# Issue of the attention-probability block exchange through DRAM: splitting its quadrant writes over two DMA queues, with a deferred half in some iterations

A Trainium2 kernel in Tile, reviewed for correctness before it was run.

## The reference

~~~python
import numpy as np
import jax
import jax.numpy as jnp
def _softmax(x, axis=-1):
    return jax.nn.softmax(x, axis=axis)
def _gelu(x):
    return jax.nn.gelu(x, approximate=True)
def _silu(x):
    return jax.nn.silu(x)
def _sigmoid(x):
    return jax.nn.sigmoid(x)
def _layernorm(x, axis=-1, eps=1e-05):
    m = jnp.mean(x, axis=axis, keepdims=True)
    v = jnp.var(x, axis=axis, keepdims=True)
    return (x - m) / jnp.sqrt(v + eps)
def _scatter_add(tgt, idx, src, axis=0):
    return tgt.at[idx].add(src)
def _segment_sum(src, seg, n):
    return jax.ops.segment_sum(src, seg, n)
kernel_name = 'mk_adaln_ffn_d2_seqx_r8_d34ab4'
def setup_inputs(seed: int=0):
    np.random.seed(seed)
    _w = jnp.asarray
    def _rec_inputs():
        import jax
        import jax.numpy as jnp
        _rk = jax.random.key(seed)
        x = -0.000125 + 0.9999 * jax.random.normal(jax.random.fold_in(_rk, 1), (8, 128, 512), jnp.float32)
        _lenS = 128 - jax.random.randint(jax.random.fold_in(_rk, 7), (8,), 0, max(1, 128 // 4) + 1, jnp.int32)
        _lenS2 = 128 - jax.random.randint(jax.random.fold_in(_rk, 8), (8,), 0, max(1, 128 // 4) + 1, jnp.int32)
        itok_B_3_7 = jax.random.randint(jax.random.fold_in(_rk, 11), (8,), 3, 8, jnp.int32)
        itok_Bx16_0_63 = jax.random.randint(jax.random.fold_in(_rk, 12), (8, 16), 0, 64, jnp.int32)
        itok_B_207_1644 = jax.random.randint(jax.random.fold_in(_rk, 13), (8,), 207, 1645, jnp.int32)
        return (x, itok_B_3_7, itok_Bx16_0_63, itok_B_207_1644)
    x, itok_B_3_7, itok_Bx16_0_63, itok_B_207_1644 = _rec_inputs()
    def _L0_cond_setup():
        import jax, jax.numpy as jnp
        import numpy as np
        MAX_LORAS, OUT, IN = (8, 512, 512)
        B, S = (4, 256)
        key = jax.random.key(seed)
        k1, k2, k3 = jax.random.split(key, 3)
        x = jax.random.normal(k1, (B, S, IN), dtype=jnp.float32)
        weight = jax.random.normal(k2, (MAX_LORAS, OUT, IN), dtype=jnp.float32) * 0.02
        adapter_ids = jax.random.randint(k3, (B,), 0, MAX_LORAS, dtype=jnp.int32)
        return {'x': x, 'weight': weight, 'adapter_ids': adapter_ids}
    _L0_cond_all = _L0_cond_setup()
    _L0_cond_in = {k: v for k, v in _L0_cond_all.items() if k in ('weight',)}
    del _L0_cond_all
    def _L0_ffn_setup():
        import jax, jax.numpy as jnp
        import numpy as np
        B, S, D_IN, D_OUT = (2, 256, 512, 512)
        E, K, R = (8, 2, 16)
        SCALING = 32.0 / 16.0
        key = jax.random.key(seed)
        ks = jax.random.split(key, 6)
        x = jax.random.normal(ks[0], (B, S, D_IN), dtype=jnp.float32)
        gate_w = jax.random.normal(ks[1], (E, D_IN), dtype=jnp.float32) * 0.02
        base_w = jax.random.normal(ks[2], (D_OUT, D_IN), dtype=jnp.float32) * 0.02
        base_b = jax.random.normal(ks[3], (D_OUT,), dtype=jnp.float32) * 0.02
        lora_A = jax.random.normal(ks[4], (E, R, D_IN), dtype=jnp.float32) * 0.02
        lora_B = jax.random.normal(ks[5], (E, D_OUT, R), dtype=jnp.float32) * 0.02
        return {'x': x, 'gate_w': gate_w, 'base_w': base_w, 'base_b': base_b, 'lora_A': lora_A, 'lora_B': lora_B}
    _L0_ffn_all = _L0_ffn_setup()
    _L0_ffn_in = {k: v for k, v in _L0_ffn_all.items() if k in ('gate_w', 'base_w', 'base_b', 'lora_A', 'lora_B')}
    del _L0_ffn_all
    def _L1_cond_setup():
        import jax, jax.numpy as jnp
        import numpy as np
        B, S, HID = (4, 128, 512)
        D, HQ, HK = (128, 32, 8)
        PAGES, PSIZE, NPP = (64, 32, 16)
        THETA = 10000.0
        EPS = 1e-06
        SCALE = 1.0 / float(np.sqrt(D))
        def _rmsnorm(t, w):
            var = jnp.mean(t * t, axis=-1, keepdims=True)
            return t * jax.lax.rsqrt(var + EPS) * w
        def _rope(t, pos):
            inv_freq = 1.0 / THETA ** (jnp.arange(0, D, 2, dtype=jnp.float32) / D)
            freqs = pos[..., None].astype(jnp.float32) * inv_freq
            cos = jnp.cos(freqs)[:, :, None, :]
            sin = jnp.sin(freqs)[:, :, None, :]
            t1, t2 = (t[..., :D // 2], t[..., D // 2:])
            return jnp.concatenate([t1 * cos - t2 * sin, t2 * cos + t1 * sin], axis=-1)
        key = jax.random.key(seed)
        ks = jax.random.split(key, 10)
        x = jax.random.normal(ks[0], (B, S, HID), jnp.float32)
        Wq = jax.random.normal(ks[1], (HQ * D, HID), jnp.float32) * 0.02
        Wk = jax.random.normal(ks[2], (HK * D, HID), jnp.float32) * 0.02
        Wv = jax.random.normal(ks[3], (HK * D, HID), jnp.float32) * 0.02
        Wo = jax.random.normal(ks[4], (HID, HQ * D), jnp.float32) * 0.02
        q_norm_w = jax.random.uniform(ks[5], (D,), jnp.float32)
        k_norm_w = jax.random.uniform(ks[6], (D,), jnp.float32)
        k_cache = jax.random.normal(ks[7], (PAGES, PSIZE, HK, D), jnp.float32)
        v_cache = jax.random.normal(ks[8], (PAGES, PSIZE, HK, D), jnp.float32)
        block_table = jnp.arange(B * NPP, dtype=jnp.int32).reshape(B, NPP)
        cache_seqlens = jax.random.randint(ks[9], (B,), 0, 475).astype(jnp.int32)
        return dict(x=x, Wq=Wq, Wk=Wk, Wv=Wv, Wo=Wo, q_norm_w=q_norm_w, k_norm_w=k_norm_w, k_cache=k_cache, v_cache=v_cache, block_table=block_table, cache_seqlens=cache_seqlens)
    _L1_cond_all = _L1_cond_setup()
    _L1_cond_in = {k: v for k, v in _L1_cond_all.items() if k in ('Wq', 'Wk', 'Wv', 'Wo', 'q_norm_w', 'k_norm_w', 'k_cache', 'v_cache')}
    del _L1_cond_all
    def _L1_ffn_setup():
        import jax, jax.numpy as jnp
        import numpy as np
        IN_F = 512
        OUT_F = 512
        RANK = 8
        NUM_EXPERTS = 64
        TOP_K = 16
        ROUTER_DIM = 16
        ALPHA = 32
        SCALING = ALPHA / TOP_K
        BOTTLENECK = NUM_EXPERTS * RANK
        key = jax.random.key(seed)
        ks = jax.random.split(key, 5)
        x = jax.random.normal(ks[0], (4, 512, IN_F), dtype=jnp.float32)
        bound_a = float(np.sqrt(6.0 / IN_F))
        A_w = jax.random.uniform(ks[1], (BOTTLENECK, IN_F), jnp.float32, -bound_a, bound_a)
        B_w = jax.random.normal(ks[2], (OUT_F, BOTTLENECK), dtype=jnp.float32) * 0.02
        Wq_w = jax.random.normal(ks[3], (ROUTER_DIM, IN_F), dtype=jnp.float32) * 0.02
        keys = jax.random.normal(ks[4], (NUM_EXPERTS, ROUTER_DIM), dtype=jnp.float32) * 0.01
        return {'x': x, 'A_w': A_w, 'B_w': B_w, 'Wq_w': Wq_w, 'keys': keys}
    _L1_ffn_all = _L1_ffn_setup()
    _L1_ffn_in = {k: v for k, v in _L1_ffn_all.items() if k in ('A_w', 'B_w', 'Wq_w', 'keys')}
    del _L1_ffn_all
    return {'x': x, 'itok_B_3_7': itok_B_3_7, 'itok_Bx16_0_63': itok_Bx16_0_63, 'itok_B_207_1644': itok_B_207_1644, 'L0_cond_weight': _L0_cond_in['weight'], 'L0_ffn_gate_w': _L0_ffn_in['gate_w'], 'L0_ffn_base_w': _L0_ffn_in['base_w'], 'L0_ffn_base_b': _L0_ffn_in['base_b'], 'L0_ffn_lora_A': _L0_ffn_in['lora_A'], 'L0_ffn_lora_B': _L0_ffn_in['lora_B'], 'L1_cond_Wq': _L1_cond_in['Wq'], 'L1_cond_Wk': _L1_cond_in['Wk'], 'L1_cond_Wv': _L1_cond_in['Wv'], 'L1_cond_Wo': _L1_cond_in['Wo'], 'L1_cond_q_norm_w': _L1_cond_in['q_norm_w'], 'L1_cond_k_norm_w': _L1_cond_in['k_norm_w'], 'L1_cond_k_cache': _L1_cond_in['k_cache'], 'L1_cond_v_cache': _L1_cond_in['v_cache'], 'L1_ffn_A_w': _L1_ffn_in['A_w'], 'L1_ffn_B_w': _L1_ffn_in['B_w'], 'L1_ffn_Wq_w': _L1_ffn_in['Wq_w'], 'L1_ffn_keys': _L1_ffn_in['keys']}
def reference(x, itok_B_3_7, itok_Bx16_0_63, itok_B_207_1644, L0_cond_weight, L0_ffn_gate_w, L0_ffn_base_w, L0_ffn_base_b, L0_ffn_lora_A, L0_ffn_lora_B, L1_cond_Wq, L1_cond_Wk, L1_cond_Wv, L1_cond_Wo, L1_cond_q_norm_w, L1_cond_k_norm_w, L1_cond_k_cache, L1_cond_v_cache, L1_ffn_A_w, L1_ffn_B_w, L1_ffn_Wq_w, L1_ffn_keys):
    import jax
    import jax.numpy as jnp
    def _L0_cond_ref(x, weight, adapter_ids):
        import jax, jax.numpy as jnp
        import numpy as np
        MAX_LORAS, OUT, IN = (8, 512, 512)
        B, S = (4, 256)
        w = weight[adapter_ids]
        return jnp.einsum('bsi,boi->bso', x, w)
    def _L0_ffn_ref(x, gate_w, base_w, base_b, lora_A, lora_B):
        import jax, jax.numpy as jnp
        import numpy as np
        B, S, D_IN, D_OUT = (2, 256, 512, 512)
        E, K, R = (8, 2, 16)
        SCALING = 32.0 / 16.0
        gate_logits = jnp.einsum('bsd,ed->bse', x, gate_w)
        weights, selected = jax.lax.top_k(gate_logits, K)
        weights = jax.nn.softmax(weights.astype(jnp.float32), axis=2).astype(x.dtype)
        result = jnp.einsum('bsd,od->bso', x, base_w) + base_b
        w_full = jnp.sum(jax.nn.one_hot(selected, E, dtype=x.dtype) * weights[..., None], axis=2)
        low = jnp.einsum('bsd,erd->ebsr', x, lora_A)
        lora_out = jnp.einsum('ebsr,eor,bse->bso', low, lora_B, w_full)
        result = result + SCALING * lora_out
        return result
    def _L1_cond_ref(x, Wq, Wk, Wv, Wo, q_norm_w, k_norm_w, k_cache, v_cache, block_table, cache_seqlens):
        import jax, jax.numpy as jnp
        import numpy as np
        B, S, HID = (4, 128, 512)
        D, HQ, HK = (128, 32, 8)
        PAGES, PSIZE, NPP = (64, 32, 16)
        THETA = 10000.0
        EPS = 1e-06
        SCALE = 1.0 / float(np.sqrt(D))
        def _rmsnorm(t, w):
            var = jnp.mean(t * t, axis=-1, keepdims=True)
            return t * jax.lax.rsqrt(var + EPS) * w
        def _rope(t, pos):
            inv_freq = 1.0 / THETA ** (jnp.arange(0, D, 2, dtype=jnp.float32) / D)
            freqs = pos[..., None].astype(jnp.float32) * inv_freq
            cos = jnp.cos(freqs)[:, :, None, :]
            sin = jnp.sin(freqs)[:, :, None, :]
            t1, t2 = (t[..., :D // 2], t[..., D // 2:])
            return jnp.concatenate([t1 * cos - t2 * sin, t2 * cos + t1 * sin], axis=-1)
        bsz, seqlen, _ = x.shape
        q = jnp.einsum('bsd,ed->bse', x, Wq).reshape(bsz, seqlen, HQ, D)
        k = jnp.einsum('bsd,ed->bse', x, Wk).reshape(bsz, seqlen, HK, D)
        v = jnp.einsum('bsd,ed->bse', x, Wv).reshape(bsz, seqlen, HK, D)
        q = _rmsnorm(q, q_norm_w)
        k = _rmsnorm(k, k_norm_w)
        pos = cache_seqlens[:, None] + jnp.arange(seqlen)[None, :]
        q = _rope(q, pos)
        k = _rope(k, pos)
        L = NPP * PSIZE
        kc = k_cache[block_table].reshape(bsz, L, HK, D)
        vc = v_cache[block_table].reshape(bsz, L, HK, D)
        k_all = jnp.concatenate([kc, k], axis=1)
        v_all = jnp.concatenate([vc, v], axis=1)
        valid_c = jnp.arange(L)[None, :] < cache_seqlens[:, None]
        valid = jnp.concatenate([valid_c, jnp.ones((bsz, seqlen), dtype=bool)], axis=1)
        rep = HQ // HK
        k_all = jnp.repeat(k_all, rep, axis=2)
        v_all = jnp.repeat(v_all, rep, axis=2)
        scores = jnp.einsum('bqhd,bkhd->bhqk', q, k_all) * SCALE
        scores = jnp.where(valid[:, None, None, :], scores, -1e+30)
        probs = jax.nn.softmax(scores, axis=-1)
        o = jnp.einsum('bhqk,bkhd->bqhd', probs, v_all)
        o = o.reshape(bsz, seqlen, HQ * D)
        return jnp.einsum('bse,de->bsd', o, Wo)
    def _L1_ffn_ref(x, A_w, B_w, Wq_w, keys):
        import jax, jax.numpy as jnp
        import numpy as np
        IN_F = 512
        OUT_F = 512
        RANK = 8
        NUM_EXPERTS = 64
        TOP_K = 16
        ROUTER_DIM = 16
        ALPHA = 32
        SCALING = ALPHA / TOP_K
        BOTTLENECK = NUM_EXPERTS * RANK
        q = jnp.einsum('bsd,rd->bsr', x, Wq_w)
        scores = jnp.einsum('bsr,er->bse', q, keys)
        top_vals, top_idx = jax.lax.top_k(scores, TOP_K)
        top_w = jax.nn.softmax(top_vals, axis=-1)
        gate = jnp.sum(jax.nn.one_hot(top_idx, NUM_EXPERTS, dtype=top_w.dtype) * top_w[..., None], axis=-2)
        z = jnp.einsum('bsd,nd->bsn', x, A_w)
        z = z.reshape(*z.shape[:-1], NUM_EXPERTS, RANK)
        z_gated = (z * gate[..., None]).reshape(*z.shape[:-2], BOTTLENECK)
        out = jnp.einsum('bsn,on->bso', z_gated, B_w) * SCALING
        return out
    x = x + _L0_ffn_ref(_L0_cond_ref(x, L0_cond_weight, itok_B_3_7), L0_ffn_gate_w, L0_ffn_base_w, L0_ffn_base_b, L0_ffn_lora_A, L0_ffn_lora_B)
    x = x + _L1_ffn_ref(_L1_cond_ref(x, L1_cond_Wq, L1_cond_Wk, L1_cond_Wv, L1_cond_Wo, L1_cond_q_norm_w, L1_cond_k_norm_w, L1_cond_k_cache, L1_cond_v_cache, itok_Bx16_0_63, itok_B_207_1644), L1_ffn_A_w, L1_ffn_B_w, L1_ffn_Wq_w, L1_ffn_keys)
    return x
_drawn_inputs = setup_inputs
def setup_inputs(seed=0):
    import zlib
    import numpy as np
    out = dict(_drawn_inputs(seed))
    spreads = {}
    factors = {'L0_ffn_gate_w': 2.886,
     'L0_ffn_base_b': 3.072,
     'L1_cond_Wq': 8.0,
     'L1_cond_Wk': 8.0,
     'L1_cond_Wv': 8.0,
     'L1_cond_Wo': 8.0,
     'L1_cond_q_norm_w': 8.0,
     'L1_cond_k_norm_w': 8.0,
     'L1_cond_k_cache': 8.0,
     'L1_cond_v_cache': 8.0,
     'L1_ffn_A_w': 8.0,
     'L1_ffn_B_w': 8.0,
     'L1_ffn_Wq_w': 8.0,
     'L1_ffn_keys': 8.0}
    for name, (base, spread) in spreads.items():
        noise = np.random.default_rng([zlib.crc32(name.encode()), seed]).standard_normal(out[name].shape)
        drawn = base * np.exp(spread * noise) if base else spread * noise
        out[name] = jnp.asarray(drawn.astype(out[name].dtype))
    for name, factor in factors.items():
        out[name] = (out[name] * factor).astype(out[name].dtype)
    return out
~~~

## The kernel before

This version passed the check below.

Parts that the change does not touch are left out, as marked.

~~~python
from contextlib import ExitStack
import concourse.bass as bass
import concourse.tile as tile
from concourse import mybir
from concourse.bass import ds
from concourse.masks import make_identity
from concourse._compat import with_exitstack
F32 = mybir.dt.float32
I32 = mybir.dt.int32
AF = mybir.ActivationFunctionType
ALU = mybir.AluOpType
AX = mybir.AxisListType
PSUM = bass.MemoryType.PSUM
P = 128
B = 8
S = 128
DM = 512
NC = DM // P
E0, K0, R0 = 8, 2, 16
SC0 = 2.0
D = 128
HKV, REP = 8, 4
NH = REP + 1
PAGES, PSIZE, NPP = 64, 32, 16
L = NPP * PSIZE
LC = L // P
NK = L + S
GH = 2
NQ = HKV // GH
HW = NH // 2 * D + D
QD = P // 32
PW = REP * (LC + 1) * 32
XW = PW + NH * 32
EPS = 1e-6
SCALE = D ** -0.5
E1, R1, RD = 64, 8, 16
SC1 = 2.0
WARM = 32
TINY = 2.0 ** -60
EXPONENT = 0x7F800000
BIG = 3.0e38
MASKED = 1.0e30
PI = 3.141592653589793
PI_LOW = 3.1415925
INV_2PI = 0.15915494309189535
ROUND = 12582912.0
# ... lines 47 to 75 left out
):
# ... lines 77 to 88 left out
    const = ctx.enter_context(tc.tile_pool(name="const", bufs=1))
    keep = ctx.enter_context(tc.tile_pool(name="keep", bufs=1))
    wp = ctx.enter_context(tc.tile_pool(name="wp", bufs=1))
    kvp = ctx.enter_context(tc.tile_pool(name="kvp", bufs=2))
    ids = const.tile([1, B], I32, name="ids")
    nc.sync.dma_start(out=ids, in_=lora_ids)
    pg = const.tile([1, B * NPP], I32, name="pg")
    vrow = const.tile([P, NQ, B * LC], I32, name="vrow")
    ident = const.tile([P, P], F32, name="ident")
    make_identity(nc, ident)
    half_pi = const.tile([P, 1], F32, name="half_pi")
    nc.gpsimd.memset(half_pi, PI / 2)
    mhalf = const.tile([P, NH], F32, name="mhalf")
    nc.gpsimd.memset(mhalf, -0.5)
    nw = const.tile([P, 2, D], F32, name="nw")
# ... lines 104 to 107 left out
    kidx = const.tile([P, NK], F32, name="kidx")
    nc.gpsimd.memset(kidx[:, L:], -BIG)
    lenf = const.tile([P, B], F32, name="lenf")
    up = const.tile([P, B], F32, name="up")
    down = const.tile([P, B], F32, name="down")
    eps = const.tile([P, B], F32, name="eps")
    cos = const.tile([P, B, D // 2], F32, name="cos")
    sin = const.tile([P, B, D // 2], F32, name="sin")
    xo = keep.tile([P, B // 2, 7, 2, S], F32, name="xo")
    yp = ctx.enter_context(tc.tile_pool(name="yp", bufs=3))
    dram = ctx.enter_context(tc.tile_pool(name="dram", bufs=1, space=bass.MemoryType.DRAM))
    y_d = [dram.tile([P, DM], F32, name=f"yd_{b}") for b in range(B)]
    x1_d = [dram.tile([P, DM], F32, name=f"x1d_{b}") for b in range(B)]
    ya_t = {}
    def load_y(st):
        t = yp.tile([P, DM], F32, tag="ya", name=f"ya_{st}")
        nc.sync.dma_start(out=t, in_=y_d[st % B])
        ya_t[st] = t
    wq_t, wo_t = {}, {}
# ... lines 127 to 145 left out
    def load_o(g, first=0, end=REP):
        if first == 0:
            wo_t[g] = wp.tile([P, REP, DM], F32, tag="wo", name=f"wo_{g}", bufs=GH + 1)
# ... lines 149 to 152 left out
    def gather(step, first=0, end=NPP):
        hf, b = divmod(step, B)
        if first == 0:
            kv_t[step] = (
                kvp.tile([P, NPP, GH, PSIZE], F32, tag="kt", name=f"kt_{step}"),
                kvp.tile([P, LC, GH * D], F32, tag="vt", name=f"vt_{step}", bufs=3),
            )
        kt, vt = kv_t[step]
        for j in range(first, end):
            at = b * NPP + j
            page = nc.sync.value_load(pg[0:1, at : at + 1])
            nc.sync.dma_start(
                out=kt[:, j, :, :].rearrange("p g t -> p (g t)"),
                in_=kc[hf, ds(page, 1)].rearrange("o p f -> p (o f)"),
            )
    def gather_v(step, first=0, end=LC):
        hf, b = divmod(step, B)
        for c in range(first, end):
            at = b * LC + c
            nc.gpsimd.indirect_dma_start(
                out=kv_t[step][1][:, c, :],
                out_offset=None,
                in_=vc,
                in_offset=bass.IndirectOffsetOnAxis(ap=vrow[:, hf, at : at + 1], axis=0),
            )
    ps_s = ctx.enter_context(tc.tile_pool(name="ps_s", bufs=2, space=PSUM))
    ps_1 = ctx.enter_context(tc.tile_pool(name="ps_1", bufs=1, space=PSUM))
    def bank(tag, name):
        return ps_1.tile([P, DM], F32, tag=tag, name=name)
    def banks(name):
        return ps_s.tile([P, 2 * DM], F32, tag="s", name=name)
    pj = ctx.enter_context(tc.tile_pool(name="pj", bufs=1))
    units = [(st, st // B * GH + j) for st in range(NQ * B) for j in range(GH)]
    NU = len(units)
    rs_t, qk_t, vn_t, tab_t, c_t, part_t = {}, {}, {}, {}, {}, {}
    def make_tables(st):
        b = st % B
        t = pj.tile([P, 2, 4, D // 2], F32, tag="tab", name=f"tab_{st}", bufs=2)
# ... lines 191 to 196 left out
    PRODUCTS = {
# ... lines 198 to 205 left out
    def project(k, j, products):
        pr, g = k % (B // 2), k // (B // 2) * GH + j
        key = k, j
        for i in products:
# ... lines 210 to 217 left out
            if i == 1:
                part_t[key] = pj.tile([P, HW], F32, tag="u", name=f"u_{k}_{j}")
                nc.scalar.copy(part_t[key], ps)
                c_t[4 * k + j] = pj.tile([P, 2 * HW], F32, tag="c0", name=f"c0_{k}_{j}", bufs=2)
                c_t[4 * k + 2 + j] = pj.tile([P, 2 * HW], F32, tag="c1", name=f"c1_{k}_{j}", bufs=2)
# ... lines 223 to 236 left out
    def project_whole(k, j, r, c):
        u = 4 * k + 2 * r + j
        if u not in c_t:
            c_t[u] = pj.tile([P, 2 * HW], F32, tag=f"c{r}", name=f"c{r}_{k}_{j}", bufs=2)
# ... lines 241 to 252 left out
    def norms(u):
        cs, b = c_t[u], units[u][0] % B
        ss = pj.tile([P, NH], F32, tag="ss", name=f"ss_{u}", bufs=5)
        sq = pj.tile([P, D], F32, tag="sq", name=f"sq_{u}")
# ... lines 257 to 259 left out
        vn = pj.tile([P, D], F32, tag="vn", name=f"vn_{u}", bufs=6)
# ... lines 261 to 263 left out
        rs = pj.tile([P, NH], F32, tag="rs", name=f"rs_{u}", bufs=5)
        nc.gpsimd.tensor_tensor(rs, ss, mhalf, ALU.pow)
        rs_t[u] = rs
    def rotate_q(u):
        cs, tab = c_t[u], tab_t[units[u][0]]
        q = cs.rearrange("p (x n) -> p x n", x=2)[:, :, : 2 * D]
        ca = pj.tile([P, NH, 2, D // 2], F32, tag="ca", name=f"ca_{u}")
        sa = pj.tile([P, NH, 2, D // 2], F32, tag="sa", name=f"sa_{u}")
# ... lines 272 to 281 left out
    def rotate_k(u):
        cs, rs, tab = c_t.pop(u), rs_t[u], tab_t[units[u][0]]
        ca, sa = qk_t[u]
        for i, o in enumerate((ca, sa)):
# ... lines 286 to 297 left out
    def transpose_qk(u, home=None):
        qk = qk_t.pop(u)
        t = banks(f"tq_{u}")
        for h in range(NH):
# ... lines 302 to 304 left out
        if home is None:
            home = pj.tile([P, NH * S], F32, tag="qkT", name=f"qkT_{u}", bufs=2)
        nc.scalar.copy(home, t[:, : NH * S])
        qkT_t[u] = home.rearrange("p (h s) -> p h s", h=NH)
    with ExitStack() as l0:
        w0p = l0.enter_context(tc.tile_pool(name="w0p", bufs=1))
        p2 = l0.enter_context(tc.tile_pool(name="l0_2", bufs=2))
        sm = l0.enter_context(tc.tile_pool(name="l0_s", bufs=2))
        loaded = {}
        def l0_load(b):
            xT = p2.tile([P, NC, S], F32, tag="xT", name=f"xT_{b}", bufs=3)
            eng = nc.scalar if b == 0 else nc.sync
            eng.dma_start(out=xT.rearrange("p c n -> p (c n)"), in_=xt[b])
            if b == 0:
                nc.scalar.dma_start(out=glw.rearrange("p c n -> p (c n)"), in_=gate_low)
            wt = wt_home.pop(b)
            a = nc.sync.value_load(ids[0:1, b : b + 1])
            at = (0, P, 2 * P, DM) if b == 0 else (0, DM)
            for n, end in zip(at, at[1:]):
                nc.sync.dma_start(
                    out=wt.rearrange("p o n -> p (o n)")[:, NC * n : NC * end],
                    in_=w0[ds(a, 1), :, NC * n : NC * end].rearrange("e p n -> p (e n)"),
                )
            loaded[b] = [xT, wt]
        def l0_load_x(b):
            xb = p2.tile([P, DM], F32, tag="xb", name=f"xb_{b}", bufs=3)
            nc.sync.dma_start(out=xb, in_=x[b])
            loaded[b].append(xb)
        glw = w0p.tile([P, NC, E0 + E0 * R0], F32, name="glw")
        bww = w0p.tile([P, NC, DM], F32, name="bww")
        lb = w0p.tile([P, DM], F32, name="lb")
        bias = yp.tile([P, DM], F32, tag="ya", name="bias")
        wt_home = {}
        pairs = [wp.tile([P, 7, 2 * HW], F32, tag="wqkv", name=f"wqkv_{i}", bufs=GH) for i in (0, 1)]
# ... lines 339 to 342 left out
        for b in (5, 6, 7):
            wt_7 = wp.tile([P, NC, DM], F32, tag="wo", name=f"wt_{b}", bufs=GH + 1)
            wt_home[b] = wt_7
        wt_home[4] = w0p.tile([P, NC, DM], F32, name="wt_4")
        l0_load(0)
        nc.sync.dma_start(out=bww, in_=base_w.rearrange("(c p) n -> p c n", p=P))
        l0_load(1)
        nc.sync.dma_start(out=lb, in_=lora_b)
        nc.sync.dma_start(out=pg, in_=pages)
        nc.sync.dma_start(out=bias, in_=base_b.to_broadcast([P, DM]))
        l0_load_x(0)
        l0_load(2)
# ... lines 355 to 362 left out
        pf = w0p.tile([P, 1], F32, name="pf")
# ... lines 364 to 370 left out
        vpg = w0p.tile([P, B * LC], I32, name="vpg")
        for i in range(QD):
            nc.gpsimd.dma_start(
                out=vpg[i * 32 : (i + 1) * 32], in_=vpages[i : i + 1].to_broadcast([32, B * LC])
            )
        own = w0p.tile([P, 1], I32, name="own")
        nc.gpsimd.iota(own, pattern=[[0, 1]], base=0, channel_multiplier=1)
        def l0_rows():
            nc.vector.tensor_scalar(own, own, PSIZE - 1, None, ALU.bitwise_and)
            nc.vector.tensor_scalar(vpg, vpg, PSIZE, None, ALU.mult)
            nc.vector.tensor_tensor(vpg, vpg, own.to_broadcast([P, B * LC]), ALU.add)
            for i in range(NQ):
                nc.vector.tensor_scalar(vrow[:, i], vpg, i * PAGES * PSIZE, None, ALU.add)
        leni = w0p.tile([P, B], I32, name="leni")
        nc.gpsimd.dma_start(out=leni, in_=lens.to_broadcast([P, B]))
        fr = w0p.tile([P, D // 2], F32, name="fr")
        nc.gpsimd.dma_start(out=fr, in_=inv_freq.to_broadcast([P, D // 2]))
        ang = yp.tile([P, B, D // 2], F32, tag="ya", name="ang")
        kk = yp.tile([P, B, D // 2], F32, tag="ya", name="kk")
        def l0_angles(part):
            if part == 0:
                nc.vector.tensor_copy(lenf, leni)
                pos = w0p.tile([P, B], F32, name="pos")
                nc.vector.tensor_scalar(pos, lenf, pf, None, ALU.add)
                nc.vector.tensor_tensor(
                    ang,
# ... lines 397 to 400 left out
                nc.vector.tensor_scalar(kk, ang, INV_2PI, ROUND, ALU.mult, ALU.add)
                nc.vector.tensor_scalar(kk, kk, ROUND, None, ALU.subtract)
            elif part == 1:
                for c in (C1, C2, C3):
# ... lines 405 to 412 left out
        def l0_adapter(b, first):
            xT, wt, xb = loaded[b]
            if first:
                cp_t[b] = banks(f"cp_{b}")
                lg_t[b] = sm.tile([P, E0 + 8], F32, tag="lg", name=f"lg_{b}")
# ... lines 418 to 427 left out
            if not first:
                cT_t[b] = p2.tile([P, NC, S], F32, tag="cT", name=f"cT_{b}")
                nc.scalar.copy(cT_t[b].rearrange("p c s -> p (c s)"), cp_t[b][:, :DM])
        def l0_base(b):
            cT = cT_t.pop(b)
            xb = loaded.pop(b)[2]
            gl = cp_t.pop(b)[:, DM : DM + E0 + E0 * R0]
            for c in range(NC):
                nc.tensor.matmul(
# ... lines 437 to 439 left out
            for c in range(NC):
                nc.tensor.matmul(
                    out=bp, lhsT=cT[:, c, :], rhs=bww[:, c, :], start=(c == 0), stop=False
                )
            lg = lg_t.pop(b)
            nc.vector.tensor_copy(lg[:, :E0], gl[:, :E0])
            top = sm.tile([P, 8], F32, tag="top", name=f"top_{b}")
            nc.vector.max(out=top, in_=lg[:, :E0])
            nv = sm.tile([P, 1], F32, tag="nv", name=f"nv_{b}")
            nc.vector.tensor_scalar_mul(nv, top[:, 0:1], -1.0)
            nc.vector.memset(top[:, K0:], BIG)
            rep = sm.tile([P, E0 + 8], F32, tag="rep", name=f"rep_{b}")
            nc.vector.match_replace(out=rep, in_to_replace=top, in_values=lg, imm_value=-BIG)
            ex = sm.tile([P, E0], F32, tag="ex", name=f"ex_{b}")
            nc.scalar.activation(ex, lg[:, :E0], AF.Exp, bias=nv)
            wf = sm.tile([P, E0], F32, tag="wf", name=f"wf_{b}")
            nc.vector.tensor_tensor(wf, rep[:, :E0], lg[:, :E0], ALU.not_equal)
            nc.vector.tensor_tensor(wf, wf, ex, ALU.mult)
            den = sm.tile([P, 1], F32, tag="den", name=f"den_{b}")
# ... lines 459 to 461 left out
            low = p2.tile([P, E0, R0], F32, tag="low", name=f"low_{b}")
# ... lines 463 to 470 left out
        def l0_turn_low(b):
# ... lines 472 to 474 left out
            lowT_t[b] = p2.tile([P, S], F32, tag="lowT", name=f"lowT_{b}")
            nc.scalar.copy(lowT_t[b], tp[:, :S])
        def l0_experts(b):
            bp, low, xb = state.pop(b)
            nc.tensor.matmul(out=bp, lhsT=lowT_t.pop(b), rhs=lb, start=False, stop=True)
            x1 = p2.tile([P, DM], F32, tag="x1", name=f"x1_{b}")
            nc.vector.tensor_tensor(x1, bp, xb, ALU.add)
            nc.sync.dma_start(out=x1_d[b], in_=x1)
            s, d = up[:, b : b + 1], down[:, b : b + 1]
            nc.vector.reduce_max(d, x1, axis=AX.X, apply_absolute_value=True)
            nc.vector.tensor_scalar(d, d, TINY, None, ALU.max)
            nc.vector.reciprocal(s, d)
            nc.vector.tensor_scalar(s.bitcast(I32), s.bitcast(I32), EXPONENT, None, ALU.bitwise_and)
            nc.scalar.activation(xb, x1, AF.Copy, scale=s)
            nc.vector.reciprocal(d, s)
            nc.gpsimd.tensor_scalar(eps[:, b : b + 1], s, s, EPS, ALU.mult, ALU.mult)
            state[b] = xb
        def l0_turn(b):
            x1 = state.pop(b)
            tp = banks(f"x1tp_{b}") if b >= B - 2 else bank("q", f"x1tp_{b}")
            for c in range(NC):
# ... lines 496 to 566 left out
    def f_weights(piece):
        if piece == 0:
            w = wp.tile([P, 7 * 2 * HW], F32, tag="wqkv", name="fw", bufs=GH)
# ... lines 570 to 588 left out
    def f_turn(b, sb, psum):
        yb = ya_t.pop((NQ - 1) * B + b)
        tp = psum("tp", [P, NC, S])
        for c in range(NC):
            nc.tensor.transpose(tp[:, c, :], yb[:, c * P : (c + 1) * P], ident)
        yT = sb("yT", [P, NC, S])
        nc.scalar.copy(yT, tp)
        return yT
    def f_project(b, yT, sb, psum):
        sp = psum("r", [P, E1])
        for c in range(NC):
            nc.tensor.matmul(
                out=sp,
                lhsT=yT[:, c, :],
                rhs=fw_t["s"][:, c, :],
                start=(c == 0),
                stop=(c == NC - 1),
            )
        z = psum("z", [P, DM])
        for c in range(NC):
            nc.tensor.matmul(
                out=z,
                lhsT=yT[:, c, :],
                rhs=fw_t["a"][:, c, :],
                start=(c == 0),
                stop=(c == NC - 1),
            )
        return sp, z
    def f_gate(b, sp, z, sb, psum):
        sc = sb("sc", [P, E1])
        nc.vector.tensor_copy(sc, sp)
        top = sb("top", [P, 8])
        nc.vector.max(out=top, in_=sc)
        nv = sb("nv", [P, 1])
        nc.vector.tensor_scalar_mul(nv, top[:, 0:1], -1.0)
        r1 = sb("r1", [P, E1])
        nc.vector.match_replace(out=r1, in_to_replace=top, in_values=sc, imm_value=-BIG)
        top2 = sb("top2", [P, 8])
        nc.vector.max(out=top2, in_=r1)
        r2 = sb("r2", [P, E1])
        nc.vector.match_replace(out=r2, in_to_replace=top2, in_values=r1, imm_value=-BIG)
        ex = sb("ex", [P, E1])
        nc.scalar.activation(ex, sc, AF.Exp, bias=nv)
        wf = sb("wf", [P, E1])
        nc.vector.tensor_tensor(wf, r2, sc, ALU.not_equal)
        nc.vector.tensor_tensor(wf, wf, ex, ALU.mult)
        den = sb("den", [P, 1])
        nc.vector.reduce_sum(den, wf, axis=AX.X)
        nc.vector.reciprocal(den, den)
        nc.vector.tensor_scalar(wf, wf, den, SC1, ALU.mult, ALU.mult)
        zg = sb("zg", [P, DM])
        nc.vector.tensor_tensor(
            zg.rearrange("p (e r) -> p e r", e=E1),
            z.rearrange("p (e r) -> p e r", e=E1),
            wf.unsqueeze(2).to_broadcast([P, E1, R1]),
            ALU.mult,
        )
        zg_t[b] = zg
    zT_t = {}
    def z_turn(b, tp, sb):
        zg = zg_t.pop(b)
        for c in range(NC):
            nc.tensor.transpose(tp[:, c * S : (c + 1) * S], zg[:, c * P : (c + 1) * P], ident)
        zT = sb("zT", [P, NC, S])
        nc.scalar.copy(zT.rearrange("p c s -> p (c s)"), tp)
        zT_t[b] = zT
    with ExitStack() as l1:
        wk1 = l1.enter_context(tc.tile_pool(name="l1_1", bufs=1))
        wk2 = l1.enter_context(tc.tile_pool(name="l1_2", bufs=2))
        pp = l1.enter_context(tc.tile_pool(name="l1_p", bufs=3))
        sm = l1.enter_context(tc.tile_pool(name="l1_s", bufs=5))
        dram_x = l1.enter_context(
            tc.tile_pool(name="dram_x", bufs=3, space=bass.MemoryType.DRAM)
        )
        p_t, pb_t, pT_t, den_t, o_t, oT_t, y_t = {}, {}, {}, {}, {}, {}, {}
        mask_t, px_t, qkb_t = {}, {}, {}
        def make_mask(st):
            b = st % B
            m = wk1.tile([P, NK], F32, tag="mask", name=f"mask_{st}")
            nc.vector.tensor_scalar(m, kidx, lenf[:, b : b + 1], MASKED, ALU.is_ge, ALU.mult)
            mask_t[st] = m
        def new_pb(u):
            if u == 0:
                pb_t[u] = xo.rearrange("p r x c s -> p r (x c s)")[:, :, 8 * S : 8 * S + PW]
                return
            pb_t[u] = wk1.tile([P, QD, XW], F32, tag="pb", name=f"pb_{u}")
        def blocks_qk(u, w):
            nc.vector.transpose(
                pb_t[w][:, :, PW:].rearrange("p i (h a) -> p h i a", a=32),
                qk_t.pop(u).rearrange("p h t d -> p h (t d)").rearrange(
                    "p h (i a) -> p h i a", a=32
                ),
            )
        s_t = {}
        def scores(u, h):
            st, g = units[u]
            kt, _ = kv_t[st]
            qkT = qkT_t[u]
            s = banks(f"s_{u}_{h}")
            nc.tensor.matmul(
                out=s[:, :L], lhsT=qkT[:, h, :], rhs=kt[:, :, g % GH, :], start=True, stop=True
            )
            nc.tensor.matmul(
                out=s[:, L:NK], lhsT=qkT[:, h, :], rhs=qkT[:, REP, :], start=True, stop=True
            )
            s_t[u, h] = s
        def mask_exp(u, h):
            st, g = units[u]
            p = pp.tile([P, NK], F32, tag="p", name=f"p_{u}_{h}")
            low = sm.tile([P, 1], F32, tag="low", name=f"low_{u}_{h}")
            nc.vector.tensor_tensor_reduce(
                out=p,
                in0=s_t.pop((u, h))[:, :NK],
                in1=mask_t[st],
                scale=rs_t[u][:, h : h + 1],
                scalar=BIG,
                op0=ALU.add,
                op1=ALU.min,
                accum_out=low,
            )
            den = sm.tile([P, 1], F32, tag="den", name=f"den_{u}_{h}")
            nc.scalar.activation(p, p, AF.Exp, bias=low, scale=-1.0, accum_out=den)
            p_t[u, h], den_t[u, h] = p, den
        def normalize(u, h):
            den = den_t.pop((u, h))
            nc.vector.reciprocal(den, den)
            nc.gpsimd.tensor_scalar(p_t[u, h], p_t[u, h], den, 1.0, ALU.mult, ALU.mult)
        def blocks(u, h):
            w = (LC + 1) * 32
            nc.vector.transpose(
                pb_t[u][:, :, h * w : (h + 1) * w].rearrange("p i (j a) -> p j i a", a=32),
                p_t.pop((u, h)).rearrange("p (j i a) -> p j i a", i=QD, a=32),
            )
        def exchange_out(u):
            pb = pb_t.pop(u)
            m = dram_x.tile([QD, 32, QD, XW], F32, tag="px", name=f"px_{u}")
            w = XW if u + 2 in range(3, NU) else PW
            for i in range(QD):
                nc.sync.dma_start(
                    out=m[:, :, i, :w].rearrange("k b f -> b k f"),
                    in_=pb[i * 32 : (i + 1) * 32, :, :w],
                )
            px_t[u] = m
        def exchange_in(u):
            m = px_t.pop(u).rearrange("k b i f -> (k b) i f")
            if u + 2 in range(3, NU):
                qkb = wk1.tile([P, QD, NH * 32], F32, tag="qkb", name=f"qkb_{u + 2}")
                nc.sync.dma_start(out=qkb, in_=m[:, :, PW:])
                qkb_t[u + 2] = qkb
            pT = wk2.tile([P, QD, PW], F32, tag="pT", name=f"pT_{u}")
            nc.sync.dma_start(out=pT, in_=m[:, :, :PW])
            pT_t[u] = pT
        def heads_qk(u):
            qkT = pj.tile([P, NH * S], F32, tag="qkT", name=f"qkT_{u}", bufs=2)
            qkT = qkT.rearrange("p (h s) -> p h s", h=NH)
            nc.scalar.copy(
                qkT.rearrange("p h (i a) -> p h i a", a=32),
                qkb_t.pop(u).rearrange("p i (h a) -> p h i a", a=32),
            )
            qkT_t[u] = qkT
        def values(u):
            st, g = units[u]
            _, vt = kv_t[st]
            j = g % GH
            pT = pT_t.pop(u).rearrange("p i (h j a) -> p j i h a", h=REP, a=32)
            o = bank("o", f"o_{u}")
            for c in range(LC + 1):
                nc.tensor.matmul(
                    out=o,
                    lhsT=vt[:, c, j * D : (j + 1) * D] if c < LC else vn_t.pop(u),
                    rhs=pT[:, c],
                    start=(c == 0),
                    stop=(c == LC),
                )
            o_t[u] = o
        def evict_o(u):
            oT = wk1.tile([P, REP, S], F32, tag="oT", name=f"oT_{u}")
            nc.scalar.copy(
                oT.rearrange("p h (i a) -> p h i a", a=32),
                o_t.pop(u).rearrange("p (i h a) -> p h i a", i=QD, h=REP),
            )
            oT_t[u] = oT
        def output(u, h):
            st, g = units[u]
            j = g % GH
            if h == 0 and j == 0:
                y_t[st] = bank("y", f"y_{st}")
            nc.tensor.matmul(
                out=y_t[st],
                lhsT=oT_t[u][:, h, :],
                rhs=wo_t[g][:, h, :],
                start=(h == 0 and j == 0),
                stop=(h == REP - 1 and j == GH - 1),
            )
        def add_output(u):
            st, g = units[u]
            del oT_t[u]
            if g % GH < GH - 1:
                return
            y = y_t.pop(st)
            last = st >= (NQ - 1) * B
            if g < GH:
                ya_t[st] = yp.tile([P, DM], F32, tag="ya", name=f"ya_{st}")
                nc.vector.tensor_copy(ya_t[st], y)
            else:
                t = y_home[st % B] if last and st % B < 4 else ya_t[st]
                nc.vector.tensor_tensor(t, y, ya_t[st], ALU.add)
                ya_t[st] = t
            if not last:
                nc.sync.dma_start(out=y_d[st % B], in_=ya_t.pop(st))
        LAST = {NU - 5 + b: b for b in range(B - 1)}
        y_home, yT_t, room_t = {}, {}, {}
        def rooms():
            w = wp.tile([P, 7 * 2 * HW], F32, tag="wqkv", name="rooms", bufs=GH)
            at = [0]
            def part(size):
                at[0] += size
                return w[:, at[0] - size : at[0]]
            for b in range(B - 1):
                room_t["zg", b] = part(DM)
            for i in range(2):
                room_t["yT", i] = part(DM)
                room_t["small", i] = part(352)
        def room(b):
            at = [0]
            def sb(n, shape):
                if n in ("yT", "zg", "zT"):
                    v = room_t[n, b if n != "yT" else b % 2]
                    return v if len(shape) == 2 else v.rearrange("p (c s) -> p c s", c=shape[1])
                at[0] += -(-shape[1] // 8) * 8
                return room_t["small", b % 2][:, at[0] - -(-shape[1] // 8) * 8 :][:, : shape[1]]
            def psum(n, shape):
                t = bank("kv" if n == "z" else "q", f"f{n}_{b}")
                if len(shape) == 2:
                    return t[:, : shape[1]]
                t = t[:, : shape[1] * shape[2]]
                return t.rearrange("p (c s) -> p c s", c=shape[1])
            return sb, psum
        def iteration(u):
            on = lambda v: 0 <= v < NU
            fb = LAST.get(u)
            r, group = u % 16, (u // 16 + 1) * GH
            f = room(fb) if fb is not None else None
            if u % 4 == 3:
                k, j, four = (u + 5) // 4, 0, True
            elif u % 4 == 0:
                k, j, four = (u + 4) // 4, 0, False
            elif u % 4 == 1:
                k, j, four = (u + 3) // 4, 1, True
            else:
                k, j, four = (u + 2) // 4, 1, False
            slots = ()
            if 2 < u and k < NU // 4:
                slots = (1, 2, 6) if four else (4, 5, 3)
            st = u // GH
            pages = on(u) and 1 < st + 1 < NQ * B
            first, end = ((0, 10), (10, NPP))[u % GH]
            if pages:
                gather(st + 1, first, first + 3)
            if on(u - 1):
                exchange_in(u - 1)
            if pages:
                gather(st + 1, first + 3, end)
            if pages:
                gather_v(st + 1, u % GH * LC // GH, (u % GH + 1) * LC // GH)
            if on(u + 3) and u % GH == 1:
                make_tables(units[u + 3][0])
            if u % GH == 0 and B <= st - 1 < NQ * B:
                load_y(st - 1)
            if on(u - 3):
                evict_o(u - 3)
            if u >= NU and fb is not None:
                yT_t[fb] = f_turn(fb, *f)
            if u > NU:
                z = u - NU - 1
                z_turn(z, bank("q" if z else "kv", f"ztp_{z}"), lambda n, shape: y_home[
                    z
                ].rearrange("p (c s) -> p c s", c=NC))
            for h in range(REP):
                if on(u):
                    scores(u, h)
                    mask_exp(u, h)
                    if h > 0:
                        normalize(u, h - 1)
                    if h == 1:
                        if u == 2:
                            rotate(4)
                        elif u == 3:
                            sums_q(1, 3, 2)
                        elif u == 4:
                            sums_q(1, 4, 1)
                        elif r in (10, 11, 12, 13) and u < NU - 8:
                            sums_q(group + r // 12, *((3, 2), (4, 1))[r % 2])
                    if h == 2:
                        new_pb(u)
                        if u + 2 in range(3, NU):
                            blocks_qk(u + 2, u)
                    if h > 1:
                        blocks(u, h - 2)
                    if h == 1 and u == NU - 5:
                        f_fold(f[1])
                    if h == 2 and fb is not None:
                        yT_t[fb] = f_turn(fb, *f)
                if on(u - 3):
                    output(u - 3, h)
                if h > 0 and slots:
                    project(k, j, slots[h - 1 : h])
                if u < 3 and h in (1, 3):
                    project_whole(1, *[(0, 1, h // 2), (1, h // 2, 1), (1, h // 2, 0)][u])
            if on(u - 3):
                add_output(u - 3)
            if on(u + 1) and (u + 1) % GH == 0:
                make_mask(units[u + 1][0])
            if u + 1 in range(3, NU):
                heads_qk(u + 1)
            if u < NU - 8:
                if r in (8, 9, 10, 11):
                    load_q(group + r // 10, r % 2, r % 2 + 2)
                if r in (12, 13):
                    load_o(group, r % 2 * 2, r % 2 * 2 + 2)
            if 16 < u < NU and r in (1, 2):
                load_o(group - 1, r * 2 - 2, r * 2)
            if NU - 8 < u < NU - 2:
                f_weights(u - NU + 7)
            if u == 2:
                sums_q(0, 1)
            if on(u):
                normalize(u, REP - 1)
            if u == 0:
                norms(4)
            elif 4 < u + 3 < NU:
                norms(u + 3)
            if on(u):
                blocks(u, REP - 2)
                blocks(u, REP - 1)
                exchange_out(u)
            if 4 < u + 3 < NU:
                rotate(u + 3)
                if four and slots:
                    project(k, j, (7,))
            if u in (2, 5, 7, 9):
                sums_x({2: 2, 5: 3, 7: 0, 9: 1}[u])
            if u == NU - 14:
                t = wp.tile([P, 4 * DM], F32, tag="wo", name="y_home", bufs=GH + 1)
                y_home.update({b: t[:, b * DM : (b + 1) * DM] for b in range(4)})
            if u == NU - 6:
                rooms()
            if fb is not None:
                f_gate(fb, *f_project(fb, yT_t.pop(fb), *f), *f)
            if on(u - 2):
                values(u - 2)
        make_mask(0)
        gather(1, 8)
        for u in range(NU + 3):
            iteration(u)
    with ExitStack() as l2:
        p2 = l2.enter_context(tc.tile_pool(name="f_2", bufs=2))
        sm = l2.enter_context(tc.tile_pool(name="f_s", bufs=3))
        x1_t, first_t = {}, {}
        def home(b):
            def sb(n, shape):
                pool = p2 if n in ("yT", "zg", "zT") else sm
                return pool.tile(shape, F32, tag=n, name=f"f{n}_{b}")
            t = banks(f"fp_{b}")
            def psum(n, shape):
                v = t[:, DM:] if n == "z" else t[:, :DM] if n == "tp" else t[:, : shape[1]]
                return v.rearrange("p (c s) -> p c s", c=NC) if n == "tp" else v
            return sb, psum
        def f_load_x(b):
            x1 = p2.tile([P, DM], F32, tag="x1", name=f"fx1_{b}", bufs=4)
            nc.sync.dma_start(out=x1, in_=x1_d[b])
            x1_t[b] = x1
        def f_begin(b):
            sb, psum = home(b)
            first_t[b] = f_turn(b, sb, psum), sb, psum
        def f_first(b):
            yT, sb, psum = first_t.pop(b)
            f_gate(b, *f_project(b, yT, sb, psum), sb, psum)
        def f_turn_z(t):
            b = t
            sb = lambda n, shape: p2.tile(shape, F32, tag=n, name=f"f{n}_{b}")
            z_turn(b, bank("q" if t % 2 else "kv", f"ztp_{t}"), sb)
        def f_second(t):
            b = t
            zT, x1 = zT_t.pop(b), x1_t.pop(b)
            ot = p2.tile([P, DM], F32, tag="ot", name=f"ot_{t}")
            n = DM // 2 if t == B - 1 else DM
            for k in range(0, DM, n):
                op = bank("kv" if k else "y" if t % 2 else "o", f"op_{t}_{k}")
                for c in range(NC):
                    nc.tensor.matmul(
                        out=op[:, k : k + n],
                        lhsT=zT[:, c, :],
                        rhs=fw_t["b"][:, c, k : k + n],
                        start=(c == 0),
                        stop=(c == NC - 1),
                    )
                nc.vector.tensor_tensor(
                    ot[:, k : k + n], op[:, k : k + n], x1[:, k : k + n], ALU.add
                )
                nc.sync.dma_start(out=out[b, :, k : k + n], in_=ot[:, k : k + n])
            if t + 4 < B:
                f_load_x(t + 4)
        for t in range(4):
            f_load_x(t)
        f_second(0)
        f_begin(7)
        f_turn_z(2)
        f_second(1)
        f_first(7)
        for t in range(3, B):
            f_turn_z(t)
            f_second(t - 1)
        f_second(B - 1)
def kernel(
    x,
    itok_B_3_7,
    itok_Bx16_0_63,
    itok_B_207_1644,
    L0_cond_weight,
    L0_ffn_gate_w,
    L0_ffn_base_w,
    L0_ffn_base_b,
    L0_ffn_lora_A,
    L0_ffn_lora_B,
    L1_cond_Wq,
    L1_cond_Wk,
    L1_cond_Wv,
    L1_cond_Wo,
    L1_cond_q_norm_w,
    L1_cond_k_norm_w,
    L1_cond_k_cache,
    L1_cond_v_cache,
    L1_ffn_A_w,
    L1_ffn_B_w,
    L1_ffn_Wq_w,
    L1_ffn_keys,
):
    import numpy as np
    import concourse.bacc as bacc
    from concourse.bass_utils import run_bass_kernel_spmd
    wq = L1_cond_Wq.reshape(HKV, REP * D, DM)
    wk = L1_cond_Wk.reshape(HKV, D, DM)
    wv = L1_cond_Wv.reshape(HKV, D, DM)
    arrays = {
        "x": x,
        "xt": x.reshape(B, S, NC, P).transpose(0, 3, 2, 1).reshape(B, P, NC * S),
        "lora_ids": itok_B_3_7.reshape(1, B),
        "pages": itok_Bx16_0_63.reshape(1, B * NPP),
        "vpages": itok_Bx16_0_63.reshape(B * LC, QD).T,
        "lens": itok_B_207_1644.reshape(1, B),
        "w0": L0_cond_weight.reshape(E0, NC, P, NC, P)
        .transpose(0, 4, 1, 3, 2)
        .reshape(E0, P, NC * DM),
        "base_w": L0_ffn_base_w.T,
        "base_b": L0_ffn_base_b.reshape(1, DM),
        "gate_low": np.concatenate([L0_ffn_gate_w, L0_ffn_lora_A.reshape(E0 * R0, DM)])
        .reshape(E0 + E0 * R0, NC, P)
        .transpose(2, 1, 0)
        .reshape(P, NC * (E0 + E0 * R0)),
# ... lines 1049 to 1072 left out
    args = [
        nc.dram_tensor(k, v.shape, mybir.dt.from_np(v.dtype), kind="ExternalInput").ap()
        for k, v in arrays.items()
    ]
    args.append(nc.dram_tensor("out_x", (B, S, DM), F32, kind="ExternalOutput").ap())
    with tile.TileContext(nc) as tc:
        adaln_ffn_kernel(tc, *args)
    return run_bass_kernel_spmd(nc, [arrays], core_ids=[0]).results[0]["out_x"]
~~~

## The change

The exchange of transposed 32x32 blocks through DRAM used four writes, all issued from the sync queue, which also issues the page gathers, weight loads and read-backs. The change issues quadrants 0 and 1 from sync and quadrants 2 and 3 from the scalar queue, so that SP spends less time on issue. In the iterations where that would hold up the Scalar engine, `exchange_out` returns its `write` helper and the second half is issued early in the next iteration, before the read-back. `evict_o` moves ahead of that point so that the output eviction does not sit behind the DMA wait.

~~~diff
--- before.py
+++ after.py
@@ -720,16 +720,20 @@
                 p_t.pop((u, h)).rearrange("p (j i a) -> p j i a", i=QD, a=32),
             )
         def exchange_out(u):
             pb = pb_t.pop(u)
-            m = dram_x.tile([QD, 32, QD, XW], F32, tag="px", name=f"px_{u}")
+            m = px_t[u] = dram_x.tile([QD, 32, QD, XW], F32, tag="px", name=f"px_{u}")
             w = XW if u + 2 in range(3, NU) else PW
-            for i in range(QD):
-                nc.sync.dma_start(
-                    out=m[:, :, i, :w].rearrange("k b f -> b k f"),
-                    in_=pb[i * 32 : (i + 1) * 32, :, :w],
-                )
-            px_t[u] = m
+            def write(eng, *quadrants):
+                for i in quadrants:
+                    eng.dma_start(
+                        out=m[:, :, i, :w].rearrange("k b f -> b k f"),
+                        in_=pb[i * 32 : (i + 1) * 32, :, :w],
+                    )
+            write(nc.sync, 0, 1)
+            if u % 16 in (9, 10, 11, 12, 13) and 8 < u < NU - 8:
+                return write
+            write(nc.scalar, 2, 3)
         def exchange_in(u):
             m = px_t.pop(u).rearrange("k b i f -> (k b) i f")
             if u + 2 in range(3, NU):
                 qkb = wk1.tile([P, QD, NH * 32], F32, tag="qkb", name=f"qkb_{u + 2}")
@@ -823,8 +827,9 @@
                     return t[:, : shape[1]]
                 t = t[:, : shape[1] * shape[2]]
                 return t.rearrange("p (c s) -> p c s", c=shape[1])
             return sb, psum
+        late_t = []
         def iteration(u):
             on = lambda v: 0 <= v < NU
             fb = LAST.get(u)
             r, group = u % 16, (u // 16 + 1) * GH
@@ -844,8 +849,12 @@
             pages = on(u) and 1 < st + 1 < NQ * B
             first, end = ((0, 10), (10, NPP))[u % GH]
             if pages:
                 gather(st + 1, first, first + 3)
+            if on(u - 3):
+                evict_o(u - 3)
+            if late_t:
+                late_t.pop()(nc.scalar, 2, 3)
             if on(u - 1):
                 exchange_in(u - 1)
             if pages:
                 gather(st + 1, first + 3, end)
@@ -854,10 +863,8 @@
             if on(u + 3) and u % GH == 1:
                 make_tables(units[u + 3][0])
             if u % GH == 0 and B <= st - 1 < NQ * B:
                 load_y(st - 1)
-            if on(u - 3):
-                evict_o(u - 3)
             if u >= NU and fb is not None:
                 yT_t[fb] = f_turn(fb, *f)
             if u > NU:
                 z = u - NU - 1
@@ -920,9 +927,11 @@
                 norms(u + 3)
             if on(u):
                 blocks(u, REP - 2)
                 blocks(u, REP - 1)
-                exchange_out(u)
+                late_t.append(exchange_out(u))
+                if late_t[-1] is None:
+                    late_t.pop()
             if 4 < u + 3 < NU:
                 rotate(u + 3)
                 if four and slots:
                     project(k, j, (7,))
~~~

## The check

The check is the build for the chip, then a run in the instruction-level simulator with its race detector on. The run must end, and the outputs must be finite and agree with the reference within bounds. The ways it can end:

A. it passes
B. a data race: two accesses to the same memory (SBUF, PSUM or DRAM) that nothing orders, a PSUM bank conflict among them
C. a semaphore race: a wait that different increments can meet, or an increment or clear that is not ordered with a wait and can change what the wait sees
D. deadlock or hang: instructions wait on each other for ever, whether the build finds the cycle, the simulator stops, or the run times out
E. NaN or inf turns up in an output or on the way
F. wrong values: finite, but they differ from the reference by more than the check allows
G. a read of memory that was never written or still holds another tile's data, or an access out of bounds
H. the build refuses the kernel: no space, an operand or instruction that the hardware rules do not allow, or a check of the builder such as low-precision accumulation
I. the chip stops the program with an error

## The review, before the run

**Deferred writes, trip by trip.** `NU` is 4·8·2 = 64. The condition `u % 16 in (9, 10, 11, 12, 13) and 8 < u < NU - 8` selects 9–13, 25–29 and 41–45; 57–61 are cut off by `u < 56`.
- In each of these, `exchange_out(u)` returns `write`, which is appended to `late_t`.
- Iteration u+1 runs `late_t.pop()(nc.scalar, 2, 3)` unconditionally when the list is non-empty. The last pops fall in iterations 14, 30 and 46, so nothing is left over.
- In all other iterations the function returns None, and the appended None is popped at once. The list never holds more than one entry.
- `write` closes over `m`, `pb` and `w` of its own call, so a later `exchange_out` cannot rebind them.

**px (DRAM, 3 slots).** The writers are two sync and two scalar DMAs into disjoint `i`. The reader is `exchange_in(u)` in iteration u+1.
- The late pop stands above `exchange_in(u - 1)` in `iteration`, so all four writes precede the read in code order. Tile therefore gives the read waits on both queues.
- Had the pop come after it, the read would have met unwritten DRAM.
- `px_t[u]` is now set before any write, and only `exchange_in` pops it.
- The two reads of `px_{u-3}` were issued in iteration u-2. The scalar writes are a second writer of `px_{u}`, the doubtful kind of access.
- ACT has consumed both reads anyway. `heads_qk(u-1)` copies `qkb` in iteration u-2. `evict_o(u-3)` in iteration u follows `values(u-3)`, which read `pT`.

**pb (SBUF, one slot).** The late DMA reads `pb_u` into iteration u+1. The next tile comes from `new_pb(u)` at `h == 2`, with first write `blocks_qk` or `blocks` on Vector. That lies after the pop in code order, and the release of `pb_u` covers the scalar reads as well. This costs time at most.

**u = 0.** Here `pb` is the view of `xo` at columns 1024 to 1663, and `w` is `PW` because u+2 = 2 is outside `range(3, NU)`. The write is not deferred. The later `sums_x(2)` comes after it in code, and both readers are tracked.

**evict_o moved.** `oT` has one slot. `output(u-4, h)` finished in iteration u-1, before the new first write. `o_t[u-3]` comes from `values(u-3)` at the end of iteration u-1. Bank "o" is next written by `values(u-2)` at the end of iteration u. The statements it jumps over (`exchange_in`, the rest of the gathers, `make_tables`, `load_y`) touch neither `oT` nor bank "o". For u of 64 to 66 it still precedes `output`.

**Deadlock.** The late write on ACT needs Vector's `blocks` from iteration u. In the code it stands behind `evict_o(u-2)`, which needs `exchange_in(u-2)` from iteration u-1. SP's `exchange_in(u)` then waits for ACT. All edges point backward in code order, and every one-slot tile has its old accessors before its new first write.

**Semaphores.** Tile generates them. The passing version already mixes both HWDGE queues in `l0_load(0)`, though not in steady state.

**Operands.** Access patterns and dtypes are unchanged. A plain fp32 copy from the ACT queue is legal: per the Trainium skill's "DMA: Bandwidth & Descriptors", SP and ACT both issue hardware-generated DMAs over the same engines. Dynamic page addresses stay on sync, where `value_load` runs.

**Numerics.** No arithmetic changed, and the same bytes reach the same addresses.

**Least trusted place.** The scalar-queue half of `px`: a second queue writing the DRAM tile, with a cross-queue read after it.

Chances: A 89%, B 3%, C 2%, D 2.5%, E 0.5%, F 1%, G 1%, H 0.8%, I 0.2%.

Forecast: A

## The result

The version passed the check.

## An earlier try

An earlier version of this change produced NaN or inf:

~~~text
NonfiniteError: px_9_2441 has 40960 nan elements, 50%
~~~

From that version to this one:

~~~diff
--- before.py
+++ after.py
@@ -844,32 +844,32 @@
                 k, j, four = (u + 2) // 4, 1, False
             slots = ()
             if 2 < u and k < NU // 4:
                 slots = (1, 2, 6) if four else (4, 5, 3)
             st = u // GH
             pages = on(u) and 1 < st + 1 < NQ * B
             first, end = ((0, 10), (10, NPP))[u % GH]
             if pages:
                 gather(st + 1, first, first + 3)
+            if on(u - 3):
+                evict_o(u - 3)
+            if late_t:
+                late_t.pop()(nc.scalar, 2, 3)
             if on(u - 1):
                 exchange_in(u - 1)
             if pages:
                 gather(st + 1, first + 3, end)
             if pages:
                 gather_v(st + 1, u % GH * LC // GH, (u % GH + 1) * LC // GH)
             if on(u + 3) and u % GH == 1:
                 make_tables(units[u + 3][0])
             if u % GH == 0 and B <= st - 1 < NQ * B:
                 load_y(st - 1)
-            if on(u - 3):
-                evict_o(u - 3)
-            if late_t:
-                late_t.pop()(nc.scalar, 2, 3)
             if u >= NU and fb is not None:
                 yT_t[fb] = f_turn(fb, *f)
             if u > NU:
                 z = u - NU - 1
                 z_turn(z, bank("q" if z else "kv", f"ztp_{z}"), lambda n, shape: y_home[
                     z
                 ].rearrange("p (c s) -> p c s", c=NC))
             for h in range(REP):
                 if on(u):
~~~

## Which parts matter

Each of these was run through the same check:

- the change without its part at lines 724 to 731 (from `m = dram_x.tile([QD, 32, QD, XW], F32, tag="px", name=f"px_{u}")`) of the kernel before: passed the check

## Why

**Late half before the read-back.** In a deferred trip, `write(nc.sync, 0, 1)` fills quadrants 0 and 1 of `px_{u}`. The other two quadrants are filled in trip u+1 by `late_t.pop()(nc.scalar, 2, 3)`. That line stands above `exchange_in(u - 1)`, which in trip u+1 reads `px_{u}`. All four writes therefore precede the read in code order, and the read is made to wait for both queues.

The earlier try decides this point. Its only difference is that the eviction and the pop stood below `exchange_in`, and it ended with `px_9_2441 has 40960 nan elements, 50%`.
- The name carries u = 9, the first trip that meets `u % 16 in (9, 10, 11, 12, 13) and 8 < u < NU - 8`.
- The first read in `exchange_in` is `m[:, :, PW:]` into `qkb`. Here `PW` is 640 and `XW` is 800, so it covers 128·4·160 = 81920 elements.
- Quadrants 2 and 3 are half of that, which is 40960, exactly the reported count.
- Tile orders a read behind the writes the code has already issued. A write that comes later in the code becomes one that waits for the read.

**The move of `evict_o`.** The run without the rewritten `exchange_out` passed. The old function returns None, so `late_t` does nothing, and what remains is `evict_o` in its new place with all four writes on sync. That shows the move passes the check without the split. The reason is in the code: `o_t[u-3]` is made by `values` at the end of trip u-1, and `output(u-4, h)` has finished with the one `oT` slot in trip u-1.

**One-slot `pb`.** The late DMA still reads `pb_{u}` in trip u+1. `new_pb(u)` at `h == 2`, and the Vector writes after it, follow the pop in code order. They wait for the scalar reads.

**Three `px` slots.** The reads of `px_{u-3}` are issued by `exchange_in(u-3)` in trip u-2. Every write of `px_{u}`, on either queue, is later in the code.

**No cycle.** In code order `blocks(u, REP - 1)` comes first, at the end of trip u. The late scalar DMA comes next, early in trip u+1, then `exchange_in(u)`. The DMA waits for the blocks and the read waits for the DMA, so these waits point backward.

**List and names.** Each trip pops before it appends, so `late_t` holds at most one entry. The last deferred trip is 45 and its pop falls in trip 46. `px_t[u]` is now set on the line that makes the tile. Had `px_t[u] = m` stayed at the end of `exchange_out`, the early `return write` would have skipped it and `exchange_in` would have found no key. That slip is not run.

**Not settled.** Nothing shown says whether the bytes of `px_9` lay elsewhere than those of the earlier `px` tiles. The pop above `exchange_in` with `evict_o` left in its old place is not run. Any gain in time is not shown.

## On a chip

The read-back depends on DMAs from two issuing queues, and the Trainium skill's "DMA: Bandwidth & Descriptors" says that neither a shared queue nor a shared engine orders a DMA behind the writes it reads; only the full completion count does. The simulator pass supports the waits Tile generated here, but no chip run and no timing is shown.

## The review in hindsight

The review was right, and the deciding step is in its px section: "The late pop stands above `exchange_in(u - 1)` in `iteration`, so all four writes precede the read in code order." It went on: "Had the pop come after it, the read would have met unwritten DRAM." The earlier try is that arrangement, and it failed with NaN in exactly half of the first read-back of `px_9`.

The check of the moved `evict_o`, through `oT`, bank "o" and the statements it jumps over, is borne out by the run without the rewritten `exchange_out`.

One weak spot is real. For u = 0 the review said "The later `sums_x(2)` comes after it in code, and both readers are tracked." Where the call stands is visible, but the body of `sums_x` is among the left-out lines, so what it touches in `xo` could not be read. The conclusion did not hang on it, because that trip is not deferred.

## What to carry to other kernels

When part of a producer is deferred to a later trip, find the first consumer of the deferred bytes, in whichever trip it stands, and check that the deferred write stands above it in the code. Under Tile a read is ordered behind the writes to its tile that stand earlier in the code, so moving a write below its reader turns a dependency into a read of bytes not yet written. When a tool reports a count of bad elements, divide it by the size of each read: here one half of one slice pointed straight at the two missing quadrants.
